# A change to a kernel

A Trainium2 kernel in raw Bass. Each change is traced through the code before it is run; then its result is given, and at the end why.

## The inputs

From the reference program:

~~~python
kernel_name = 'mk_metaformer_d4_conv_nchw256_r4_7f0809'
~~~

The reference program's inputs, by name, type and shape:

~~~text
x: float32 [8, 64, 32, 32]
L0_conv_w_qkv: float32 [768, 64]
L0_conv_w_out: float32 [64, 256]
L0_conv_b_out: float32 [64]
L0_ffn_Wg: float32 [64, 8]
L0_ffn_bg: float32 [8]
L0_ffn_W1: float32 [8, 64, 256]
L0_ffn_b1: float32 [8, 256]
L0_ffn_W2: float32 [8, 256, 64]
L0_ffn_b2: float32 [8, 64]
L1_conv_W: float32 [64, 64]
L1_conv_b: float32 [64]
L1_ffn_gate_w: float32 [64, 8]
L1_ffn_gate_b: float32 [8]
L1_ffn_W1: float32 [8, 64, 128]
L1_ffn_b1: float32 [8, 128]
L1_ffn_W2: float32 [8, 128, 64]
L1_ffn_b2: float32 [8, 64]
L2_conv_ln_w: float32 [64]
L2_conv_ln_b: float32 [64]
L2_conv_skip_scale: float32 [1]
L2_conv_proj_w: float32 [64, 64]
L2_conv_proj_b: float32 [64]
L2_conv_W_in: float32 [8, 66]
L2_conv_conv_w: float32 [48, 1, 3]
L2_conv_conv_b: float32 [48]
L2_conv_dt_bias: float32 [2]
L2_conv_A_log: float32 [2]
L2_conv_D: float32 [2]
L2_conv_rms_w: float32 [16]
L2_conv_W_out: float32 [16, 8]
L2_ffn_Wg: float32 [64, 8]
L2_ffn_bg: float32 [8]
L2_ffn_W1: float32 [8, 64, 256]
L2_ffn_b1: float32 [8, 256]
L2_ffn_W2: float32 [8, 256, 64]
L2_ffn_b2: float32 [8, 64]
L3_conv_w_reduce: float32 [64, 64]
L3_conv_w_span: float32 [9, 64]
L3_conv_gamma: float32 [64]
L3_conv_beta: float32 [64]
L3_ffn_Wr: float32 [64, 8]
L3_ffn_br: float32 [8]
L3_ffn_ln_g: float32 [8, 64]
L3_ffn_ln_b: float32 [8, 64]
L3_ffn_W1: float32 [8, 64, 256]
L3_ffn_b1: float32 [8, 256]
L3_ffn_W2: float32 [8, 256, 64]
L3_ffn_b2: float32 [8, 64]
~~~

## The kernel

This version passes the check below. Parts that the changes do not touch are left out, as marked.

~~~python
from contextlib import ExitStack
import numpy as np
import concourse.bass as bass
from concourse import mybir
FP32 = mybir.dt.float32
BF16 = mybir.dt.bfloat16
ALU = mybir.AluOpType
ACT = mybir.ActivationFunctionType
AX = mybir.AxisListType
B, C, S = 8, 64, 1024
R = 2
P = R * C
Q = B // R
T = 512
NT = Q * S // T
E = 8
TOK = 128
NG = Q * S // TOK
JS = S // TOK
PARTS = 3
GW = PARTS * R * E
SPLIT, DM, DIN, DST, NH, HD = 8, 8, 16, 16, 2, 8
TAPS = 3
# ... lines 24 to 29 stand in the diff
    sizes = [("ident", P), ("center", P), ("mean64", P), ("ones64", P), ("mean16", P),
             ("pairs", P), ("heads", P), ("rank", E), ("eps5", 1), ("eps6", 1), ("ones", P),
             ("l0_wkT", 256), ("l0_wvT", 256), ("l0_wq", 128), ("l0_woT", 128), ("l0_bo", 1),
             ("l1_wT", C), ("l1_b", C)]
# ... lines 34 to 40 stand in the diff
              ("l3_g", E), ("l3_b", E)]
    at, out = 0, {}
    for name, n in sizes:
# ... lines 44 to 49 left out
        self.sem, self.base = sem, 0
    def at(self, n):
        return n + self.base
class Chain:
    def __init__(self, eng, count, start=0):
        self.eng, self.count, self.start, self.n = eng, count, start, 0
    def step(self, ins):
        self.n += 1
        ins.then_inc(self.count.sem, 1)
        self.eng.wait_ge(self.count.sem, self.count.at(self.start + self.n))
def build(nc, x_dram, w_dram, sel_dram, out_dram, stages):
    ctx = ExitStack()
    with ctx:
# ... lines 63 to 65 left out
        def count(name):
            counts.append(Count(ctx.enter_context(nc.semaphore(name))))
            return counts[-1]
        X = sb("X", [P, Q * S])
        XN = sb("XN", [P, Q * S])
# ... lines 71 to 75 left out
        scratch = [nc.dram_tensor(f"scratch_{k}", (B, P, S), FP32, kind="Internal").ap() for k in "zxbc"]
        ys_dram = nc.dram_tensor("scratch_y", (B, P, S), FP32, kind="Internal").ap()
        PS = ctx.enter_context(nc.psum_tensor("PS", [P, 8, T], FP32))
        def w(name, lo=0, hi=None, rows=slice(None)):
            at, n = COLS[name]
            return W[rows, at + lo:at + (n if hi is None else hi)]
        def apart(eng):
            eng.wait_ge(loaded.sem, CREDIT + 64)
        def half(r):
            return slice(r * C, (r + 1) * C)
        class Arena:
            def __init__(self):
                self.used = 0
            def take(self, *shape):
                n = int(np.prod(shape))
                ap = ARENA[:, self.used:self.used + n]
                self.used += n
                assert self.used <= 23600, self.used
                if len(shape) == 2:
                    ap = ap.rearrange("p (a b) -> p a b", b=shape[1])
                if len(shape) == 3:
                    ap = ap.rearrange("p (a b c) -> p a b c", b=shape[1], c=shape[2])
                return ap
# ... lines 99 to 123 left out
        a_b1 = count("a_b1")
        a_b1copy = count("a_b1copy")
        a_ctx = count("a_ctx")
# ... lines 127 to 149 stand in the diff
        b_reduced = count("b_reduced")
        b_total = count("b_total")
        c_bc = count("c_bc")
# ... lines 153 to 169 left out
        m_cleared = count("m_cleared")
        m_dt = count("m_dt")
        m_input = count("m_input")
        m_proj = count("m_proj")
        m_rate = count("m_rate")
        m_silu = count("m_silu")
# ... lines 176 to 181 stand in the diff
        o_mean = count("o_mean")
        o_normed = count("o_normed")
        o_out = count("o_out")
# ... lines 185 to 202 left out
        with nc.Block() as block:
            @block.sync
            def _(sp):
                xv = x_dram.rearrange("(q r) c s -> (r c) q s", r=R)
                for r in range(R):
                    src = x_dram.rearrange("(q r) c s -> r c q s", r=R)[r]
                    sp.dma_start(X[half(r), :].rearrange("c (q s) -> c q s", q=Q), src).then_inc(loaded.sem, 16)
# ... lines 210 to 213 left out
            def _(pool):
                for c in counts:
                    pool.sem_inc(c.sem, CREDIT)
# ... lines 217 to 219 left out
        with nc.Block() as block:
            @block.vector
            def _(dve):
                nc.vector.tensor_copy(IDB[:, :], w("ident")).then_inc(stored.sem, 1)
                dve.wait_ge(stored.sem, stored.at(1))
        def tile(buf, t):
            return buf[:, bass.ds(t * T, T)]
        def layer_norm(dst, src, eps, affine=None):
            a = Arena()
            SQ, LOG, INV, NRM = a.take(2, T), a.take(2, T), a.take(2, T), a.take(2, T)
            with nc.Block() as block:
                @block.tensor
                def _(pe):
                    with pe.Fori(0, NT // 2) as i:
# ... lines 234 to 237 left out
                        for k in range(2):
                            pe.wait_ge(ln_squared.sem, ln_squared.at(i * 2 + (k + 1)))
                            nc.tensor.matmul(PS[:, 2 + k, :], w("mean64"), SQ[:, k, :],
# ... lines 241 to 246 stand in the diff
                            nc.scalar.activation(SQ[:, k, :], PS[:, k, :], ACT.Square)\
                                .then_inc(ln_squared.sem, 1)
                        for k in range(2):
                            act.wait_ge(ln_varied.sem, ln_varied.at(i * 2 + (k + 1)))
                            nc.scalar.activation(LOG[:, k, :], PS[:, 2 + k, :], ACT.Ln, bias=w(eps))\
# ... lines 252 to 257 left out
                def _(dve):
                    with dve.Fori(0, NT // 2) as i:
                        for k in range(2):
                            dve.wait_ge(ln_inverted.sem, ln_inverted.at(i * 2 + (k + 1)))
                            if affine is None:
                                nc.vector.tensor_tensor(tile(dst, i * 2 + k), PS[:, k, :], INV[:, k, :],
                                                        ALU.mult).then_inc(ln_normed.sem, 1)
                            else:
                                nc.vector.tensor_tensor(NRM[:, k, :], PS[:, k, :], INV[:, k, :],
                                                        ALU.mult).then_inc(ln_scaled.sem, 1)
# ... lines 268 to 276 left out
        def gate(layer, over_all):
# ... lines 278 to 281 left out
            PT = a.take(NG, GW // 2).rearrange("p a b -> p (a b)").bitcast(BF16)\
# ... lines 283 to 288 left out
            with nc.Block() as block:
                @block.tensor
                def _(pe):
# ... lines 292 to 297 left out
                    for t in range(NT):
                        if t >= 2:
                            pe.wait_ge(g_rows.sem, g_rows.at(t - 1))
                        bank = PS[0:GW, 2 + t % 2, 0:T // 2].bitcast(BF16)
                        for j in range(T // TOK):
                            last = nc.tensor.transpose(bank[:, j * TOK:(j + 1) * TOK],
                                                       PTW[:, t * (T // TOK) + j, :], IDB[:, :])
# ... lines 305 to 310 stand in the diff
                    nc.scalar.activation(D, D, ACT.Exp).then_inc(g_exp.sem, 1)
                    act.wait_ge(g_cleared.sem, g_cleared.at(1))
                    for t in range(NT):
                        act.wait_ge(g_turned.sem, g_turned.at(t + 1))
                        nc.scalar.copy(WT[0:GW, t * T:(t + 1) * T],
                                       PS[0:GW, 2 + t % 2, 0:T // 2].bitcast(BF16)).then_inc(g_rows.sem, 1)
                @block.gpsimd
                def _(pool):
                    nc.gpsimd.memset(ROWS[:, 0:2 * S], 0.0).then_inc(g_cleared.sem, 1)
# ... lines 320 to 364 left out
        def experts(layer):
# ... lines 366 to 368 left out
            XS, H = a.take(2, T), a.take(2, R * T)
            WB, TMP, SUM = a.take(2, T), a.take(2, T), a.take(2, T)
            with nc.Block() as block:
                @block.sync
                def _(sp):
                    with sp.Fori(0, NT // 2) as i:
                        for k in range(2):
                            sp.wait_ge(e_hidden.sem, e_hidden.at((i * 2 + k) * NB))
                            sp.dma_start(XS[:, k, :], tile(XN, i * 2 + k)).then_inc(e_input.sem, 16)
# ... lines 378 to 410 left out
                def _(act):
                    with act.Fori(0, NT // 2) as i:
                        for k in range(2):
                            t = i * 2 + k
                            for b in range(NB):
                                act.wait_ge(e_hidden.sem, e_hidden.at(t * NB + (b + 1)))
                                nc.scalar.activation(
                                    H[:, b % 2, :], PS[:, (b % 2) * R:(b % 2) * R + R, :].rearrange("p a b -> p (a b)"),
                                    ACT.Gelu, bias=w(layer + "_b1", b, b + 1)).then_inc(e_gelu.sem, 1)
                @block.vector
                def _(dve):
                    with dve.Fori(0, NT // 2) as i:
                        for k in range(2):
                            t = i * 2 + k
                            for e in range(E):
# ... lines 426 to 431 left out
                                nc.vector.scalar_tensor_tensor(
                                    TMP[:, e % 2, :] if e else SUM[:, k, :], PS[:, 4 + e % 2, :],
                                    w(layer + "_b2", e, e + 1), WB[:, e % 2, :],
                                    ALU.add, ALU.mult).then_inc(e_scaled.sem, 1)
# ... lines 436 to 452 left out
            for c in (e_weight, e_wcopy, e_out, e_scaled):
                c.base += NT * E
            e_added.base += NT * (E - 1)
# ... lines 456 to 464 stand in the diff
                    with sp.Fori(0, Q) as q:
                        sp.wait_ge(a_out.sem, a_out.at(q * 2))
                        sp.dma_start(XS, XN[:, bass.ds(q * S, S)]).then_inc(a_input.sem, 16)
                @block.tensor
# ... lines 469 to 531 stand in the diff
                                          start=True, stop=True)
# ... lines 533 to 580 stand in the diff
                            v.scalar_tensor_tensor(xt, PS[:, 4 + h, :], w("l0_bo"), xt, ALU.add, ALU.add)\
                                .then_inc(a_done.sem, 1)
        def similarity():
            a = Arena()
            XS, SQ, RN, XH = a.take(S), a.take(S), a.take(S), a.take(S)
            TT, RL, R2 = a.take(R, JS, C), a.take(R, S), a.take(R, S)
            with nc.Block() as block:
                @block.sync
                def _(sp):
                    with sp.Fori(0, Q) as q:
                        sp.wait_ge(s_mixed.sem, s_mixed.at(q * (JS * R)))
                        sp.dma_start(XS, XN[:, bass.ds(q * S, S)]).then_inc(s_input.sem, 16)
                @block.tensor
                def _(pe):
                    mm = nc.tensor.matmul
                    with pe.Fori(0, Q) as q:
# ... lines 597 to 608 left out
                        def similar(m):
                            for r in range(R):
                                pe.wait_ge(s_relu.sem, s_relu.at(q * (JS * R) + max(m * R + r - 1, 0)))
# ... lines 612 to 615 left out
                        def mix(m):
                            if m == 0:
                                pe.wait_ge(s_tcopy.sem, s_tcopy.at((q + 1) * R))
                            for r in range(R):
                                pe.wait_ge(s_power.sem, s_power.at(q * (JS * R) + (m * R + r + 1)))
# ... lines 621 to 625 left out
                        for m in range(1, JS):
                            similar(m)
                            mix(m - 1)
# ... lines 629 to 634 stand in the diff
                        step = Chain(act, s_root, q * 2).step
                        act.wait_ge(s_chain.sem, s_chain.at(q + 1))
                        step(nc.scalar.activation(SQ, RN, ACT.Ln))
                        step(nc.scalar.activation(SQ, SQ, ACT.Exp, scale=-0.5))
                        for m in range(JS):
                            for r in range(R):
                                act.wait_ge(s_sim.sem, s_sim.at(q * (JS * R) + (m * R + r + 1)))
                                act.wait_ge(s_power.sem, s_power.at(q * (JS * R) + max(m * R + r - 1, 0)))
# ... lines 643 to 646 left out
                def _(dve):
                    v = nc.vector
                    with dve.Fori(0, Q) as q:
# ... lines 650 to 658 left out
                        v.tensor_tensor(XH, XS, SQ, ALU.mult).then_inc(s_unit.sem, 1)
                        for m in range(JS):
                            for r in range(R):
                                dve.wait_ge(s_relu.sem, s_relu.at(q * (JS * R) + (m * R + r + 1)))
                                if m:
                                    dve.wait_ge(s_mixed.sem, s_mixed.at(q * (JS * R) + (m * R + r - 1)))
                                v.tensor_tensor(R2[:, r, :], RL[:, r, :], RL[:, r, :], ALU.mult)\
                                    .then_inc(s_power.sem, 1)
                        dve.wait_ge(s_mixed.sem, s_mixed.at((q + 1) * (JS * R)))
                        for h in range(2):
                            xt = X[:, bass.ds(q * S + h * T, T)]
                            v.tensor_tensor(xt, PS[:, 6 + h, :], xt, ALU.add).then_inc(s_done.sem, 1)
# ... lines 671 to 698 stand in the diff
                    for q in range(Q):
                        for h in range(2):
# ... lines 701 to 729 stand in the diff
                    step(f(EXPA, ABS, ACT.Exp, scale=-1.0))
                    step(f(LN1, EXPA, ACT.Ln, bias=1.0))
# ... lines 732 to 755 stand in the diff
                                         ALU.add, ALU.max))
# ... lines 757 to 762 stand in the diff
            XP, U, ST, Z, YS, LAST = (a.take(2, TM), a.take(3, TM), a.take(3, TM), a.take(2, TM),
                                      a.take(2, TM), a.take(2, DST))
            DXP = a.take(2, TM)
            DT, DEC, CARRY = ROWS[:, 0:S], ROWS[:, S:2 * S], ROWS[:, 2 * S:2 * S + P]
            x_rows = scratch[1].rearrange("b (g p) s -> (b g) p s", p=HD)
            y_rows = ys_dram.rearrange("b (g p) s -> (b g) p s", p=HD)
            for th in range(S // TM):
                now = slice(th * TM, (th + 1) * TM)
                with nc.Block() as block:
# ... lines 772 to 806 left out
                    def _(dve):
                        v = nc.vector
                        dve.wait_ge(c_bc.sem, c_bc.at(4 * 16))
                        with dve.Fori(0, HD // 2) as i:
                            for k in range(2):
# ... lines 812 to 816 left out
                                def scan(n):
# ... lines 818 to 825 left out
                                    v.tensor_tensor_scan(ST[:, j % 3, :], DEC[:, now], U[:, j % 3, :], first,
                                                         ALU.mult, ALU.add).then_inc(c_scan.sem, 1)
# ... lines 828 to 838 left out
                                if th == 0:
                                    dve.wait_ge(c_kept.sem, c_kept.at((p + 1) * DST))
                                    v.tensor_scalar(CARRY[:, bass.ds(p * DST, DST)], LAST[:, k, :], 1.0, None,
                                                    ALU.mult).then_inc(c_carry.sem, 1)
# ... lines 843 to 852 left out
                                    nc.tensor.matmul(PS[:, k, :], w("ident"), Z[:, j % 2, :], start=n == 0,
                                                     stop=n == DST - 1).then_inc(c_sum.sem, 1)
                    @block.scalar
                    def _(act):
                        with act.Fori(0, HD // 2) as i:
                            for k in range(2):
# ... lines 859 to 867 left out
                                nc.scalar.copy(YS[:, k, :], PS[:, k, :]).then_inc(c_ycopy.sem, 1)
# ... lines 869 to 878 left out
        def mamba_gate():
            a = Arena()
            YL, XL, ZL, G, SQ, ROOT, YN = (a.take(R, S) for _ in range(7))
            WO = a.take(C)
            with nc.Block() as block:
# ... lines 884 to 892 left out
                def _(pe):
                    mm = nc.tensor.matmul
                    with pe.Fori(0, Q) as q:
# ... lines 896 to 903 left out
                        for r in range(R):
                            n = q * R + r
                            pe.wait_ge(o_normed.sem, o_normed.at(n + 1))
                            for h in range(2):
                                last = mm(PS[half(r), 4 + h, :], WO, YN[:, r, h * T:(h + 1) * T],
                                          start=True, stop=True)
# ... lines 910 to 915 stand in the diff
                            act.wait_ge(o_gated.sem, o_gated.at(n + 1))
                            nc.scalar.activation(SQ[:, r, :], G[:, r, :], ACT.Square).then_inc(o_squared.sem, 1)
                            act.wait_ge(o_mean.sem, o_mean.at(n + 1))
                            step = Chain(act, o_root, n * 2).step
# ... lines 920 to 924 left out
                def _(dve):
                    v = nc.vector
                    v.tensor_scalar(WO, w("m_wout"), w("m_rms"), None, ALU.mult).then_inc(o_done.sem, 1)
                    with dve.Fori(0, Q) as q:
                        for r in range(R):
# ... lines 930 to 934 left out
                            v.tensor_tensor(G[:, r, :], G[:, r, :], ZL[:, r, :], ALU.mult).then_inc(o_gated.sem, 1)
# ... lines 936 to 945 left out
        def mamba_output():
            with nc.Block() as block:
# ... lines 948 to 953 left out
                            nc.tensor.matmul(PS[:, k, :], w("m_proj"), tile(XN, t), start=True, stop=True)\
                                .then_inc(p_out.sem, 1)
                @block.vector
                def _(dve):
                    with dve.Fori(0, NT // 2) as i:
                        for k in range(2):
                            t = i * 2 + k
                            dve.wait_ge(p_out.sem, p_out.at(t + 1))
                            nc.vector.scalar_tensor_tensor(tile(X, t), PS[:, k, :], w("m_projb"), tile(X, t),
                                                           ALU.add, ALU.add).then_inc(p_done.sem, 1)
        def involution():
            a = Arena()
            RR, RN = a.take(Q * S), a.take(Q * S)
            XP = a.take(PAD, PAD)
            TMP, SUM = a.take(2, T), a.take(2, T)
            TOTAL, NEGM, SS, SD, SCALE, SHIFT = (a.take(1) for _ in range(6))
            ROWS_T = T // IMG
            with nc.Block() as block:
                @block.tensor
                def _(pe):
                    mm = nc.tensor.matmul
# ... lines 975 to 977 left out
                    for src, done in ((TOTAL, 1), (SS, 2)):
                        pe.wait_ge(b_total.sem, b_total.at(done))
                        mm(PS[:, 0, 0:1], w("pairs"), src, start=True, stop=True).then_inc(b_moment.sem, 1)
                @block.scalar
                def _(act):
# ... lines 983 to 987 left out
                    f(RN, RR, ACT.Square, bias=NEGM, accum_out=SS).then_inc(b_total.sem, 1)
                    act.wait_ge(b_moment.sem, b_moment.at(2))
                    f(SD, PS[:, 0, 0:1], ACT.Sqrt, bias=w("eps5")).then_inc(b_total.sem, 1)
# ... lines 991 to 1054 left out
        def fold_gains():
            a = Arena()
            SHIFTED = a.take(E * 2)
            with nc.Block() as block:
# ... lines 1059 to 1065 left out
                def _(dve):
# ... lines 1067 to 1069 left out
                    for e in range(E):
                        v.tensor_scalar(w("L3_w1", e * 256, (e + 1) * 256), w("L3_w1", e * 256, (e + 1) * 256),
                                        w("l3_g", e, e + 1), None, ALU.mult).then_inc(f_done.sem, 1)
# ... lines 1073 to 1096 left out
def packed(inputs):
# ... lines 1098 to 1100 left out
    def put(name, a, rows=slice(None)):
        at, n = COLS[name]
        W[rows, at:at + n] = a.reshape(a.shape[0], n)
    p = _np.arange(P)
    eye = _np.eye(P, dtype=_np.float32)
    same = (p[:, None] // C == p[None, :] // C).astype(_np.float32)
# ... lines 1107 to 1133 left out
    for name, blocks in HIDDEN.items():
# ... lines 1135 to 1138 left out
        put(name + "_b1", g["b1"].reshape(E * blocks, 128).T)
        put(name + "_w2", g["W2"].reshape(E * blocks, 128, C).transpose(1, 0, 2))
        put(name + "_b2", both(g["b2"].T))
    m = {k[8:]: v for k, v in f.items() if k.startswith("L2_conv_")}
    put("m_lnw", both(m["ln_w"][:, None]))
# ... lines 1144 to 1151 stand in the diff
        for r in range(R):
            for s in range(SPLIT):
                wdt[r, s, :, q, q * R + r, s] = m["W_in"][:, 4 * DIN:]
    put("m_wdt", wdt.reshape(P, Q * P))
    put("m_dtb", _np.tile(m["dt_bias"][:, None], (P // NH, 1)))
# ... lines 1157 to 1196 left out
~~~

## The check

Each version is built for the chip and then run in the instruction-level simulator with its race detector on. The run must end, and the outputs must be finite and agree with the reference within bounds. A version can fail by a data race, a semaphore race, a deadlock, NaN or inf, wrong values, a read of memory that it has not written, or a refusal by the build. The simulator fills memory that was never written with NaN and refuses most reads of bytes that still belong to an earlier tile.

## Change 1, to the kernel above

~~~diff
--- before.py
+++ after.py
@@ -24,6 +24,7 @@
 WIN3 = 9
 IMG = 32
 PAD = IMG + 2
+LN_EXP = "natural_log_exp_and_others"
 CREDIT = 2
 HIDDEN = {"L0": 2, "L1": 1, "L2": 2, "L3": 2}
 def columns():
@@ -34,7 +35,7 @@
     for name, blocks in HIDDEN.items():
         sizes += [(name + "_wg", R * E), (name + "_bg", E), (name + "_w1", E * blocks * 128),
                   (name + "_w2", E * blocks * C), (name + "_b1", E * blocks), (name + "_b2", E)]
-    sizes += [("m_lnw", 1), ("m_lnb", 1), ("m_win", 4 * P), ("m_cw", TAPS * 3 * DIN),
+    sizes += [("m_lnw", 1), ("m_lnb", 1), ("m_win", 4 * P), ("m_cw", TAPS * 3),
               ("m_cb", 3), ("m_wdt", Q * P), ("m_dtb", 1), ("m_alog", 1), ("m_d", 1),
               ("m_rms", 1), ("m_wout", C), ("m_skip", 1), ("m_proj", P), ("m_projb", 1),
               ("i_wr", P), ("i_ws", WIN3 * P), ("i_gamma", 1), ("i_beta", 1),
@@ -127,23 +128,19 @@
         a_ctxcopy = count("a_ctxcopy")
         a_done = count("a_done")
         a_exp = count("a_exp")
-        a_gn = count("a_gn")
-        a_gnt = count("a_gnt")
-        a_gntcopy = count("a_gntcopy")
         a_input = count("a_input")
         a_inv = count("a_inv")
         a_k = count("a_k")
-        a_kt = count("a_kt")
         a_maxed = count("a_maxed")
         a_mt = count("a_mt")
         a_mtcopy = count("a_mtcopy")
-        a_ones = count("a_ones")
         a_out = count("a_out")
-        a_row = count("a_row")
-        a_rowcopy = count("a_rowcopy")
         a_sums = count("a_sums")
         a_turned = count("a_turned")
         a_xt = count("a_xt")
+        a_xturned = count("a_xturned")
+        a_pt = count("a_pt")
+        a_gt = count("a_gt")
         b_chain = count("b_chain")
         b_cleared = count("b_cleared")
         b_moment = count("b_moment")
@@ -176,6 +173,8 @@
         m_soft = count("m_soft")
         m_stored = [count(f"m_stored{k}") for k in range(2)]
         m_taps = count("m_taps")
+        m_raw = count("m_raw")
+        m_conv = count("m_conv")
         o_done = count("o_done")
         o_gated = count("o_gated")
         o_input = [count(f"o_input{k}") for k in range(2)]
@@ -241,6 +240,7 @@
                                              start=True, stop=True).then_inc(ln_varied.sem, 1)
                 @block.scalar
                 def _(act):
+                    act.preload_act_table_set(LN_EXP)
                     with act.Fori(0, NT // 2) as i:
                         for k in range(2):
                             act.wait_ge(ln_centered.sem, ln_centered.at(i * 2 + (k + 1)))
@@ -305,6 +305,7 @@
                         last.then_inc(g_turned.sem, 1)
                 @block.scalar
                 def _(act):
+                    act.preload_act_table_set(LN_EXP)
                     act.wait_ge(g_exp.sem, g_exp.at(1))
                     if over_all:
                         nc.scalar.activation(EX, EX, ACT.Exp).then_inc(g_exp.sem, 1)
@@ -456,9 +457,12 @@
             e_fold.base += NT
         def linear_attention():
             a = Arena()
-            XS, PT, XT = a.take(S), a.take(JS, 256), a.take(JS, R, C + 1)
-            NM, ROW, RS, GN, GNT = a.take(2), a.take(256), a.take(2), a.take(2, C), a.take(256)
-            CT, B1S, MT = a.take(2, P), a.take(2, C), a.take(C)
+            XS, PC, PT, XT = a.take(S), a.take(2, S), a.take(R, JS, 2 * P), a.take(JS, R, C)
+            NM, SUM, GT, CT = a.take(2 * R), a.take(2 * R), a.take(2 * P), a.take(2 * R, P)
+            B1S, MT = a.take(2 * R, C), a.take(C)
+            NU = 2 * R
+            def wide(bank, n=2):
+                return PS[:, bank:bank + n, :].rearrange("p a b -> p (a b)")
             with nc.Block() as block:
                 @block.sync
                 def _(sp):
@@ -469,63 +473,61 @@
                 def _(pe):
                     mm = nc.tensor.matmul
                     with pe.Fori(0, Q) as q:
+                        def k_of(u):
+                            r, b = divmod(u, 2)
+                            pe.wait_ge(a_exp.sem, a_exp.at(q * NU + max(u - 1, 0)))
+                            for h in range(2):
+                                last = mm(PS[:, 2 * (u % 2) + h, :], w("l0_wkT", b * P, (b + 1) * P, half(r)),
+                                          XS[half(r), h * T:(h + 1) * T], start=True, stop=True)
+                            last.then_inc(a_k.sem, 1)
+                        def turn(u):
+                            pe.wait_ge(a_exp.sem, a_exp.at(q * NU + (u + 1)))
+                            pe.wait_ge(a_pt.sem, a_pt.at(q * NU + u))
+                            for j in range(JS):
+                                last = nc.tensor.transpose(PS[:, 4 + j // 4, (j % 4) * TOK:(j % 4 + 1) * TOK],
+                                                           PC[:, u % 2, j * TOK:(j + 1) * TOK], w("ident"))
+                            last.then_inc(a_turned.sem, 1)
                         pe.wait_ge(a_input.sem, a_input.at((q + 1) * 16))
                         pe.wait_ge(a_done.sem, a_done.at(q * 2))
+                        k_of(0)
+                        k_of(1)
                         for j in range(JS):
-                            last = nc.tensor.transpose(PS[:, 4 + j // 4, (j % 4) * TOK:(j % 4 + 1) * TOK],
+                            last = nc.tensor.transpose(PS[:, 6 + j // 4, (j % 4) * TOK:(j % 4 + 1) * TOK],
                                                        XS[:, j * TOK:(j + 1) * TOK], w("ident"))
-                        last.then_inc(a_turned.sem, 1)
+                        last.then_inc(a_xturned.sem, 1)
+                        turn(0)
+                        k_of(2)
+                        turn(1)
+                        k_of(3)
+                        turn(2)
+                        turn(3)
+                        pe.wait_ge(a_xt.sem, a_xt.at(q + 1))
+                        pe.wait_ge(a_pt.sem, a_pt.at((q + 1) * NU))
+                        for j in range(JS):
+                            for r in range(R):
+                                last = mm(PS[half(r), 6, 0:2 * P], XT[:, j, r, :], PT[:, r, j, :],
+                                          start=j == 0, stop=j == JS - 1)
+                        last.then_inc(a_sums.sem, 1)
+                        pe.wait_ge(a_gt.sem, a_gt.at(q + 1))
                         for r in range(R):
-                            n = q * R + r
                             for b in range(2):
-                                pe.wait_ge(a_maxed.sem, a_maxed.at(n * 2 + b))
-                                for h in range(2):
-                                    last = mm(PS[:, h, :], w("l0_wkT", b * P, (b + 1) * P, half(r)),
-                                              XS[half(r), h * T:(h + 1) * T], start=True, stop=True)
-                                last.then_inc(a_k.sem, 1)
-                            pe.wait_ge(a_maxed.sem, a_maxed.at((n + 1) * 2))
-                            for b in range(2):
-                                last = mm(PS[r * C:r * C + 1, 6, b * P:(b + 1) * P], NM[:, b:b + 1], w("ident"),
-                                          start=True, stop=True)
-                            last.then_inc(a_row.sem, 1)
-                            pe.wait_ge(a_rowcopy.sem, a_rowcopy.at(n + 1))
-                            for j in range(JS):
-                                pe.wait_ge(a_exp.sem, a_exp.at(n * JS + max(j - 1, 0)))
-                                mm(PS[:, 2 + j % 2, 0:256], XS[half(r), j * TOK:(j + 1) * TOK],
-                                   w("l0_wkT", 0, 256, half(r)), start=True, stop=False)
-                                mm(PS[:, 2 + j % 2, 0:256], w("ones", 0, P, slice(r * C, r * C + 1)),
-                                   ROW[r * C:r * C + 1, :], start=False, stop=True).then_inc(a_kt.sem, 1)
-                            pe.wait_ge(a_exp.sem, a_exp.at((n + 1) * JS))
-                            pe.wait_ge(a_xt.sem, a_xt.at(q + 1))
-                            for b in range(2):
-                                for j in range(JS):
-                                    last = mm(PS[:, 7, b * (C + 1):(b + 1) * (C + 1)],
-                                              PT[:, j, b * P:(b + 1) * P], XT[:, j, r, :],
-                                              start=j == 0, stop=j == JS - 1)
-                            last.then_inc(a_sums.sem, 1)
-                            apart(pe)
-                            pe.wait_ge(a_gn.sem, a_gn.at(n + 1))
-                            for b in range(2):
-                                last = nc.tensor.transpose(PS[0:C, 0, b * P:(b + 1) * P], GN[:, b, :], w("ident"))
-                            last.then_inc(a_gnt.sem, 1)
-                            pe.wait_ge(a_gntcopy.sem, a_gntcopy.at(n + 1))
-                            for b in range(2):
-                                last = mm(PS[:, 1, b * P:(b + 1) * P], w("l0_wvT", b * P, (b + 1) * P, slice(0, C)),
-                                          GNT[0:C, b * P:(b + 1) * P], start=True, stop=True)
-                            last.then_inc(a_ctx.sem, 1)
-                            pe.wait_ge(a_ctxcopy.sem, a_ctxcopy.at(n + 1))
-                            for b in range(2):
-                                last = mm(PS[:, 6, b * C:(b + 1) * C], CT[:, b, :], w("l0_woT", b * C, (b + 1) * C),
-                                          start=True, stop=True)
-                            last.then_inc(a_b1.sem, 1)
-                            pe.wait_ge(a_b1copy.sem, a_b1copy.at(n + 1))
-                            for b in range(2):
-                                last = mm(PS[half(r), 2, 0:C], w("l0_wq", b * C, (b + 1) * C), B1S[:, b, :],
+                                u = r * 2 + b
+                                last = mm(PS[:, 7 - 2 * r, b * P:(b + 1) * P], w("l0_wvT", b * P, (b + 1) * P, half(r)),
+                                          GT[half(r), b * P:(b + 1) * P], start=True, stop=True)
+                        last.then_inc(a_ctx.sem, 1)
+                        pe.wait_ge(a_ctxcopy.sem, a_ctxcopy.at((q + 1) * R))
+                        for u in range(NU):
+                            last = mm(PS[:, 6, u * C:(u + 1) * C], CT[:, u, :],
+                                      w("l0_woT", (u % 2) * C, (u % 2 + 1) * C), start=True, stop=True)
+                        last.then_inc(a_b1.sem, 1)
+                        pe.wait_ge(a_b1copy.sem, a_b1copy.at(q + 1))
+                        for b in range(2):
+                            for r in range(R):
+                                last = mm(PS[half(r), 7, 0:C], w("l0_wq", b * C, (b + 1) * C), B1S[:, r * 2 + b, :],
                                           start=b == 0, stop=b == 1)
-                            last.then_inc(a_mt.sem, 1)
-                            if r == R - 1:
-                                apart(pe)
-                            pe.wait_ge(a_mtcopy.sem, a_mtcopy.at(n + 1))
+                        last.then_inc(a_mt.sem, 1)
+                        apart(pe)
+                        pe.wait_ge(a_mtcopy.sem, a_mtcopy.at(q + 1))
                         for h in range(2):
                             for r in range(R):
                                 last = mm(PS[half(r), 4 + h, :], MT[half(r), :], XS[half(r), h * T:(h + 1) * T],
@@ -533,48 +535,56 @@
                             last.then_inc(a_out.sem, 1)
                 @block.scalar
                 def _(act):
+                    act.preload_act_table_set(LN_EXP)
                     with act.Fori(0, Q) as q:
-                        for r in range(R):
-                            for j in range(JS):
-                                act.wait_ge(a_kt.sem, a_kt.at((q * R + r) * JS + (j + 1)))
-                                nc.scalar.activation(PT[:, j, :], PS[:, 2 + j % 2, 0:256], ACT.Exp)\
-                                    .then_inc(a_exp.sem, 1)
+                        for u in range(NU):
+                            act.wait_ge(a_maxed.sem, a_maxed.at(q * NU + (u + 1)))
+                            act.wait_ge(a_turned.sem, a_turned.at(q * NU + max(u - 1, 0)))
+                            if u == 0:
+                                act.wait_ge(a_b1copy.sem, a_b1copy.at(q))
+                            nc.scalar.activation(PC[:, u % 2, :], wide(2 * (u % 2)), ACT.Exp,
+                                                 bias=NM[:, u:u + 1], accum_out=SUM[:, u:u + 1])\
+                                .then_inc(a_exp.sem, 1)
+                            if u == 1:
+                                act.wait_ge(a_xturned.sem, a_xturned.at(q + 1))
+                                nc.scalar.copy(XT, wide(6).rearrange("p (j r c) -> p j r c", r=R, c=C))\
+                                    .then_inc(a_xt.sem, 1)
                 @block.vector
                 def _(dve):
                     v = nc.vector
-                    v.memset(XT[:, :, :, C:C + 1], 1.0).then_inc(a_ones.sem, 1)
-                    dve.wait_ge(a_ones.sem, a_ones.at(1))
                     with dve.Fori(0, Q) as q:
-                        dve.wait_ge(a_turned.sem, a_turned.at(q + 1))
-                        v.tensor_copy(XT[:, :, :, 0:C],
-                                      PS[:, 4:6, :].rearrange("p a (j r c) -> p (a j) r c", r=R, c=C))\
-                            .then_inc(a_xt.sem, 1)
+                        def maximum(u):
+                            dve.wait_ge(a_k.sem, a_k.at(q * NU + (u + 1)))
+                            v.tensor_reduce(NM[:, u:u + 1], wide(2 * (u % 2)), AX.X, ALU.max, negate=True)\
+                                .then_inc(a_maxed.sem, 1)
+                        def keep(u):
+                            r, b = divmod(u, 2)
+                            dve.wait_ge(a_turned.sem, a_turned.at(q * NU + (u + 1)))
+                            v.tensor_copy(PT[:, r, :, b * P:(b + 1) * P],
+                                          wide(4).rearrange("p (j d) -> p j d", d=P)).then_inc(a_pt.sem, 1)
+                        maximum(0)
+                        maximum(1)
+                        for u in range(NU):
+                            keep(u)
+                            if u + 2 < NU:
+                                maximum(u + 2)
+                        dve.wait_ge(a_exp.sem, a_exp.at((q + 1) * NU))
+                        v.reciprocal(SUM, SUM).then_inc(a_inv.sem, 1)
+                        dve.wait_ge(a_sums.sem, a_sums.at(q + 1))
+                        v.tensor_copy(GT, PS[:, 6, 0:2 * P]).then_inc(a_gt.sem, 1)
+                        dve.wait_ge(a_ctx.sem, a_ctx.at(q + 1))
                         for r in range(R):
-                            n = q * R + r
-                            for b in range(2):
-                                dve.wait_ge(a_k.sem, a_k.at(n * 2 + (b + 1)))
-                                v.tensor_reduce(NM[:, b:b + 1], PS[:, 0:2, :].rearrange("p a b -> p (a b)"),
-                                                AX.X, ALU.max, negate=True).then_inc(a_maxed.sem, 1)
-                            dve.wait_ge(a_row.sem, a_row.at(n + 1))
-                            v.tensor_copy(ROW[r * C:r * C + 1, :], PS[r * C:r * C + 1, 6, 0:256])\
-                                .then_inc(a_rowcopy.sem, 1)
-                            dve.wait_ge(a_sums.sem, a_sums.at(n + 1))
-                            G = PS[:, 7, 0:2 * (C + 1)].rearrange("p (b c) -> p b c", b=2)
-                            v.reciprocal(RS, G[:, :, C]).then_inc(a_inv.sem, 1)
-                            dve.wait_ge(a_inv.sem, a_inv.at(n + 1))
-                            v.tensor_tensor(GN, G[:, :, 0:C], RS.unsqueeze(2).to_broadcast([P, 2, C]), ALU.mult)\
-                                .then_inc(a_gn.sem, 1)
-                            dve.wait_ge(a_gnt.sem, a_gnt.at(n + 1))
-                            v.tensor_copy(GNT[0:C, :], PS[0:C, 0, 0:256]).then_inc(a_gntcopy.sem, 1)
-                            dve.wait_ge(a_ctx.sem, a_ctx.at(n + 1))
-                            v.tensor_tensor(CT, PS[:, 1, 0:256].rearrange("p (b d) -> p b d", b=2),
+                            v.tensor_tensor(CT[:, 2 * r:2 * r + 2, :],
+                                            PS[:, 7 - 2 * r, 0:2 * P].rearrange("p (b d) -> p b d", b=2),
                                             w("heads").unsqueeze(1).to_broadcast([P, 2, P]), ALU.mult)\
                                 .then_inc(a_ctxcopy.sem, 1)
-                            dve.wait_ge(a_b1.sem, a_b1.at(n + 1))
-                            v.tensor_copy(B1S, PS[:, 6, 0:2 * C].rearrange("p (b c) -> p b c", b=2))\
-                                .then_inc(a_b1copy.sem, 1)
-                            dve.wait_ge(a_mt.sem, a_mt.at(n + 1))
-                            v.tensor_copy(MT[half(r), :], PS[half(r), 2, 0:C]).then_inc(a_mtcopy.sem, 1)
+                        dve.wait_ge(a_b1.sem, a_b1.at(q + 1))
+                        dve.wait_ge(a_inv.sem, a_inv.at(q + 1))
+                        v.tensor_tensor(B1S, PS[:, 6, 0:NU * C].rearrange("p (b c) -> p b c", b=NU),
+                                        SUM.unsqueeze(2).to_broadcast([P, NU, C]), ALU.mult)\
+                            .then_inc(a_b1copy.sem, 1)
+                        dve.wait_ge(a_mt.sem, a_mt.at(q + 1))
+                        v.tensor_copy(MT, PS[:, 7, 0:C]).then_inc(a_mtcopy.sem, 1)
                         for h in range(2):
                             dve.wait_ge(a_out.sem, a_out.at(q * 2 + (h + 1)))
                             xt = X[:, bass.ds(q * S + h * T, T)]
@@ -629,6 +639,7 @@
                         mix(JS - 1)
                 @block.scalar
                 def _(act):
+                    act.preload_act_table_set(LN_EXP)
                     with act.Fori(0, Q) as q:
                         act.wait_ge(s_input.sem, s_input.at((q + 1) * 16))
                         nc.scalar.activation(SQ, XS, ACT.Square).then_inc(s_squared.sem, 1)
@@ -671,28 +682,26 @@
         TM = T
         def mamba_project():
             a = Arena()
-            XS, WK, OUT = a.take(S + TAPS - 1), a.take(TAPS, 3 * P), a.take(2, S)
+            XS, RAW, ACC, OUT = a.take(S), a.take(2, S + TAPS - 1), a.take(2, S), a.take(2, S)
             ABS, EXPA, LN1, POS, A = a.take(S), a.take(S), a.take(S), a.take(S), a.take(1)
             DT, DEC = ROWS[:, 0:S], ROWS[:, S:2 * S]
-            NU = R * 4
+            UNITS = [(r, k) for r in range(R) for k in (1, 2, 3, 0)]
+            NU, NC = len(UNITS), R * 3
             with nc.Block() as block:
                 @block.sync
                 def _(sp):
-                    sp.wait_ge(m_cleared.sem, m_cleared.at(1))
                     with sp.Fori(0, Q) as q:
                         sp.wait_ge(m_proj.sem, m_proj.at(q * NU))
-                        sp.dma_start(XS[:, TAPS - 1:], XN[:, bass.ds(q * S, S)]).then_inc(m_input.sem, 16)
-                        for r in range(R):
-                            for k in range(4):
-                                u = r * 4 + k
-                                sp.wait_ge(m_silu.sem, m_silu.at(q * NU + (u + 1)))
-                                sp.dma_start(scratch[k][bass.ds(q * R + r, 1), :, :].rearrange("a p s -> (a p) s"),
-                                             OUT[:, u % 2, :]).then_inc(m_stored[u % 2].sem, 16)
+                        sp.dma_start(XS, XN[:, bass.ds(q * S, S)]).then_inc(m_input.sem, 16)
+                        for u, (r, k) in enumerate(UNITS):
+                            sp.wait_ge(m_silu.sem, m_silu.at(q * NU + (u + 1)))
+                            sp.dma_start(scratch[k][bass.ds(q * R + r, 1), :, :].rearrange("a p s -> (a p) s"),
+                                         OUT[:, u % 2, :]).then_inc(m_stored[u % 2].sem, 16)
                     for k in range(2):
                         sp.wait_ge(m_stored[k].sem, m_stored[k].at(Q * NU // 2 * 16))
                 @block.gpsimd
                 def _(pool):
-                    nc.gpsimd.memset(XS[:, 0:TAPS - 1], 0.0).then_inc(m_cleared.sem, 1)
+                    nc.gpsimd.memset(RAW[:, :, 0:TAPS - 1], 0.0).then_inc(m_cleared.sem, 1)
                 @block.tensor
                 def _(pe):
                     mm = nc.tensor.matmul
@@ -701,29 +710,19 @@
                             last = mm(PS[:, 4 + h, :], w("m_wdt", q * P, (q + 1) * P),
                                       XN[:, q * S + h * T:q * S + (h + 1) * T], start=q == 0, stop=q == Q - 1)
                     last.then_inc(m_dt.sem, 1)
-                    pe.wait_ge(m_taps.sem, m_taps.at(TAPS))
                     with pe.Fori(0, Q) as q:
                         pe.wait_ge(m_input.sem, m_input.at((q + 1) * 16))
-                        for r in range(R):
-                            for k in range(4):
-                                u = r * 4 + k
-                                pe.wait_ge(m_silu.sem, m_silu.at(q * NU + max(u - 1, 0)))
-                                for h in range(2):
-                                    out = PS[:, 2 * (u % 2) + h, :]
-                                    if k == 0:
-                                        last = mm(out, w("m_win", 0, P, half(r)),
-                                                  XS[half(r), TAPS - 1 + h * T:TAPS - 1 + (h + 1) * T],
-                                                  start=True, stop=True)
-                                    else:
-                                        for tap in range(TAPS):
-                                            last = mm(out, WK[half(r), tap, (k - 1) * P:k * P],
-                                                      XS[half(r), tap + h * T:tap + (h + 1) * T],
-                                                      start=tap == 0, stop=tap == TAPS - 1)
-                                last.then_inc(m_proj.sem, 1)
+                        for u, (r, k) in enumerate(UNITS):
+                            pe.wait_ge(m_raw.sem, m_raw.at(q * NU + (u - 1)))
+                            for h in range(2):
+                                last = mm(PS[:, 2 * (u % 2) + h, :], w("m_win", k * P, (k + 1) * P, half(r)),
+                                          XS[half(r), h * T:(h + 1) * T], start=True, stop=True)
+                            last.then_inc(m_proj.sem, 1)
                 @block.scalar
                 def _(act):
                     f = nc.scalar.activation
                     dt_psum = PS[:, 4:6, :].rearrange("p a b -> p (a b)")
+                    act.preload_act_table_set(LN_EXP)
                     act.wait_ge(m_dt.sem, m_dt.at(1))
                     step = Chain(act, m_soft).step
                     step(f(ABS, dt_psum, ACT.Abs, bias=w("m_dtb")))
@@ -732,24 +731,37 @@
                     step(f(A, w("m_alog"), ACT.Exp))
                     act.wait_ge(m_rate.sem, m_rate.at(3))
                     f(DEC, DT, ACT.Exp, scale=A).then_inc(m_soft.sem, 1)
+                    act.wait_ge(m_cleared.sem, m_cleared.at(1))
+                    def silu(q, u):
+                        r, k = UNITS[u]
+                        act.wait_ge(m_stored[u % 2].sem, m_stored[u % 2].at((q * (NU // 2) + u // 2) * 16))
+                        if k:
+                            act.wait_ge(m_conv.sem, m_conv.at(q * NC + (r * 3 + k)))
+                            f(OUT[:, u % 2, :], ACC[:, (r * 3 + k - 1) % 2, :], ACT.Silu,
+                              bias=w("m_cb", k - 1, k)).then_inc(m_silu.sem, 1)
+                        else:
+                            act.wait_ge(m_proj.sem, m_proj.at(q * NU + (u + 1)))
+                            f(OUT[:, u % 2, :], PS[:, 2 * (u % 2):2 * (u % 2) + 2, :].rearrange("p a b -> p (a b)"),
+                              ACT.Silu).then_inc(m_silu.sem, 1)
+                    act.preload_act_table(ACT.Silu)
                     with act.Fori(0, Q) as q:
-                        for r in range(R):
-                            for k in range(4):
-                                u = r * 4 + k
+                        for u, (r, k) in enumerate(UNITS):
+                            if k:
+                                n = r * 3 + k - 1
                                 act.wait_ge(m_proj.sem, m_proj.at(q * NU + (u + 1)))
-                                act.wait_ge(m_stored[u % 2].sem, m_stored[u % 2].at((q * (NU // 2) + u // 2) * 16))
-                                bias = w("m_cb", k - 1, k) if k else 0.0
-                                f(OUT[:, u % 2, :], PS[:, 2 * (u % 2):2 * (u % 2) + 2, :].rearrange("p a b -> p (a b)"),
-                                  ACT.Silu, bias=bias).then_inc(m_silu.sem, 1)
+                                act.wait_ge(m_conv.sem, m_conv.at(q * NC + max(n - 1, 0)))
+                                f(RAW[:, n % 2, TAPS - 1:], PS[:, 2 * (u % 2):2 * (u % 2) + 2, :]
+                                  .rearrange("p a b -> p (a b)"), ACT.Copy).then_inc(m_raw.sem, 1)
+                                if k > 1:
+                                    silu(q, u - 1)
+                            else:
+                                silu(q, u - 1)
+                                silu(q, u)
+                                act.wait_ge(m_silu.sem, m_silu.at(q * NU + (u + 1)))
+                                act.sem_inc(m_raw.sem, 1)
                 @block.vector
                 def _(dve):
                     v = nc.vector
-                    for tap in range(TAPS):
-                        cw = w("m_cw", tap * 3 * DIN, (tap + 1) * 3 * DIN).rearrange("p (k f) -> p k f", f=DIN)
-                        v.tensor_tensor(WK[:, tap, :].rearrange("p (k s f) -> p k s f", s=SPLIT, f=DIN),
-                                        w("m_win", P).rearrange("p (k s f) -> p k s f", s=SPLIT, f=DIN),
-                                        cw.unsqueeze(2).to_broadcast([P, 3, SPLIT, DIN]), ALU.mult)\
-                            .then_inc(m_taps.sem, 1)
                     dve.wait_ge(m_soft.sem, m_soft.at(1))
                     step = Chain(dve, m_rate).step
                     step(v.tensor_scalar(POS, PS[:, 4:6, :].rearrange("p a b -> p (a b)"), w("m_dtb"), 0.0,
@@ -757,6 +769,26 @@
                     dve.wait_ge(m_soft.sem, m_soft.at(4))
                     step(v.tensor_tensor(DT, POS, LN1, ALU.add))
                     step(v.tensor_scalar(A, A, -1.0, None, ALU.mult))
+                    with dve.Fori(0, Q) as q:
+                        for u, (r, k) in enumerate(UNITS):
+                            if k == 0:
+                                continue
+                            n = r * 3 + k - 1
+                            raw, acc = RAW[:, n % 2, :], ACC[:, n % 2, :]
+                            dve.wait_ge(m_raw.sem, m_raw.at(q * NU + (u + 1)))
+                            dve.wait_ge(m_silu.sem, m_silu.at(q * NU + max(u - 1, 0)))
+                            step = Chain(dve, m_taps, (q * NC + n) * (TAPS - 1)).step
+                            for tap in range(TAPS):
+                                cw = w("m_cw", (k - 1) * TAPS + tap, (k - 1) * TAPS + tap + 1)
+                                if tap == 0:
+                                    step(v.tensor_scalar(acc, raw[:, 0:S], cw, None, ALU.mult))
+                                else:
+                                    ins = v.scalar_tensor_tensor(acc, raw[:, tap:tap + S], cw, acc,
+                                                                 ALU.mult, ALU.add)
+                                    if tap < TAPS - 1:
+                                        step(ins)
+                                    else:
+                                        ins.then_inc(m_conv.sem, 1)
         def mamba_scan():
             a = Arena()
             BT, CT = a.take(DST, TM), a.take(DST, TM)
@@ -910,6 +942,7 @@
                             last.then_inc(o_out.sem, 1)
                 @block.scalar
                 def _(act):
+                    act.preload_act_table_set(LN_EXP)
                     with act.Fori(0, Q) as q:
                         for r in range(R):
                             n = q * R + r
@@ -1144,8 +1177,7 @@
     put("m_lnb", both(m["ln_b"][:, None]))
     win = _np.stack([diagonal(m["W_in"][:, k * DIN:(k + 1) * DIN], SPLIT) for k in range(4)], 1)
     put("m_win", both(win))
-    cw = m["conv_w"][:, 0, :].T.reshape(1, TAPS * 3 * DIN)
-    put("m_cw", _np.tile(cw, (P, 1)))
+    put("m_cw", _np.tile(m["conv_w"].reshape(3, DIN, TAPS).transpose(1, 0, 2).reshape(DIN, -1), (SPLIT, 1)))
     put("m_cb", _np.tile(m["conv_b"].reshape(3, DIN).T, (SPLIT, 1)))
     wdt = _np.zeros((R, SPLIT, DM, Q, B, SPLIT, NH), _np.float32)
     for q in range(Q):
~~~

### Trace

1. Hunks in order.
- `LN_EXP` is added, and `m_cw` shrinks to 9 columns.
- Counts: `a_xturned`, `a_pt`, `a_gt`, `m_raw`, `m_conv` are added, seven `a_` counts go.
- Table preloads open the ScalarE stream in `layer_norm`, `gate`, `similarity`, `mamba_gate`.
- `linear_attention`: new PC, PT, XT, NM, SUM, GT, CT, B1S. K goes to banks 0-3, its transposes to 4-5, x transposes to 6-7, sums to 6, context to 7 and 5.
- `mamba_project`: projection to PSUM, ScalarE copy to RAW, VectorE taps into ACC, Silu into OUT.
- `packed`: new `m_cw` layout.

2. Space. Attention takes 1024+2048+4096+1024+4+4+256+512+256+64 = 9288 words. Mamba takes 1024+2052+2048+2048+4096+1 = 11269. Both are far under 23600. W shrinks.

3. Preloads. `preload_act_table_set` and `preload_act_table` touch no tensor. The Trainium skill, "ScalarE: Activation LUTs", names the set `natural_log_exp_and_others` and says the back end places a load before any activation that needs one. Whether the builder accepts these two calls is not decided by the printed lines.

4. Banks 0-3 in attention, NU = 4. Can `k_of(u)` overwrite a pair still being read? At q=0, `k_of(2)` waits `a_exp` ≥ 1, the Exp of unit 0, which waited `a_maxed` ≥ 1. `k_of(3)` waits ≥ 2. At q=1, `k_of(0)` and `k_of(1)` wait ≥ 4, all Exps of q=0; at q=3 they wait 12. VectorE's max precedes the Exp, so the two never read a bank at the same time.

5. PC and banks 4-5. Exp u writes `PC[:, u % 2]` after `a_turned` ≥ 4q+u-1, which is `turn(u-2)` complete; u=0,1 wait 4q. `turn(u)` waits `a_pt` ≥ 4q+u, so `keep(u-1)` has left banks 4-5. `turn(0)` at q=1 stands behind `a_done` ≥ 2, the last readers of those banks. Is PT free for `keep(0)` at q+1? The sums of q completed before `a_sums`, which VectorE waited on earlier. Closed.

6. Deadlock? VectorE runs max0, max1, keep0, max2, keep1, max3, keep2, keep3. PE runs k0, k1, x transposes, turn0, k2, turn1, k3, turn2, turn3. turn1 needs keep0 (after turn0) and exp1; max2 needs k2, issued before turn1. Exp2 needs turn0 and max2; Exp3 needs turn1 and max3. No cycle forms.

7. Banks 6, 7, 5. The sums into bank 6 wait `a_xt` ≥ q+1, so the ScalarE copy of banks 6-7 has ended. Two groups interleave, on partitions 0-63 and 64-127. The Trainium skill, "PSUM — Partial Sum Buffer", states that groups in different quadrants of a bank are independent, and warns about two row tiles writing one bank. The context matmuls use row halves r=0 and r=1 and go to `7 - 2 * r`, banks 7 and 5: separate banks. Bank 5 is free since `a_pt` ≥ 4(q+1). The four bank-6 matmuls after `a_ctxcopy` ≥ 2(q+1) each start and stop alone, and the GT copy of bank 6 ended before `a_gt`. Bank 7 is rewritten after `a_b1copy`. The final matmuls into bank 4+h from two row halves write different quadrants. The next x transposes into 6-7 follow `a_done`.

8. SUM and NM. `v.reciprocal(SUM, SUM)` waits `a_exp` ≥ 4(q+1); the B1S multiply waits `a_inv` ≥ q+1, ordering the same-engine read. Exp at q+1, u=0, waits `a_b1copy` ≥ q+1 before writing SUM again. NM is rewritten at q+1 after VectorE waited for all four Exps. XT is rewritten after `a_xturned`, later in PE order than the sums.

9. Values. Sums give GT[c, (b d)] = Σ x·exp(k). The context matmul gives [e, d], masked by `heads`. With CT as lhsT the bank-6 result has d on partitions, block u, so 1/SUM[d, u] scales the right axis. `l0_wvT` is now read on `half(1)`; its packing is left out.

10. Mamba counts. `UNITS` is k = 1,2,3,0 twice, NU = 8, NC = 6. `m_raw` rises once per unit: copies at u=0,1,2,4,5,6, `sem_inc` at u=3,7. Silu order is 0,1,2,3,…,7. PE waits `m_raw` ≥ 8q+u-1, the reader of unit u-2. At q=0, u=0 the target is base-1; the code carries `CREDIT = 2` per count, so it is 1 if the base is the credit (lines left out). For u=5 the target 4 follows `silu(3)`, through `act.wait_ge(m_silu…)` before the `sem_inc`. Closed.

11. Is that `sem_inc` ordered with the earlier copy increments? At u=3 `silu(2)` waits `m_conv` ≥ 3, which needs `m_raw` ≥ 3. So all three copies have counted before the sequencer adds the fourth, and each value has one source.

12. RAW. Slot n%2, n = 0,1,2,3,4,5 for u = 0,1,2,4,5,6. The copy waits `m_conv` ≥ 6q+n-1, convolution n-2 done; n=0,1 wait 6q. The two pad columns are zeroed by GpSimd, ScalarE waits `m_cleared`, and VectorE reads after `m_raw`. Nothing writes the pad later.

13. ACC. Convolution n overwrites the slot read by the Silu of n-2. The wait is `m_silu` ≥ 8q+u-1, Silus 0..u-2 done.
- u=2, n=2: needs silu(0), has 1.
- u=4, n=3: needs silu(1), has 3.
- u=5, n=4: needs silu(2), has 4.
- u=6, n=5: needs silu(4), has 5.
- u=0,1 at q≥1 wait 8q.
All hold. ScalarE issues copy(u) and then silu(u-1); VectorE at u needs only silu(u-2), already issued, so no cycle. `m_taps` starts at (6q+n)·2 with two steps per unit, ending at 48.

14. XS, OUT, banks. The reload waits `m_proj` ≥ 8q. Silu waits `m_stored[u % 2]` ≥ (4q+u//2)·16, and the next store on that slot cannot issue before this Silu. Removed waits: `m_cleared` on SP (XS has no pad now) and `m_taps` on PE (WK is gone). The dt banks 4-5 are untouched by the loop.

15. Weights and operands. `conv_w` (48,1,3) becomes [f, k·3+tap], tiled 8 times to 128 rows, matching output partitions (s f) and the index `(k - 1) * TAPS + tap`. `raw[:, tap:tap + S]` keeps the old shift. Each VectorE instruction has at most one PSUM input, and its SBUF inputs start on partition 0. All transposes are fp32.

16. Weighing. No traced pair is unordered and no wait is unmet. The riskiest new access is PE's rewrite of banks 2-3 at u=5 behind a sequencer increment, closed by `act.wait_ge(m_silu.sem, m_silu.at(q * NU + (u + 1)))`. What remains open is the builder's handling of the preloads and the packing of `l0_wvT`. The forecast is a pass.

Verdict before the run: it passes the check (chance of passing: 66 in 100).

### Result

The version passed the check.

## Why change 1 passed

A near version failed with a data race:

~~~text
PsumBankConflict: PSUM bank conflict (core 0): PE WRITE(PS) and the earlier PE WRITE(PS) both use PSUM bank 7, partitions 0-31, and nothing orders them: the earlier instruction is PE instruction #82 and engine PE is only synchronized with PE instructions through #80. PSUM collision: two Tensor Engine matmuls from different row tiles (stationary operands at SBUF partitions 0 and 64, tiling mode 64x128) write the same PSUM bank quadrant (partitions 0-127 and 0-127) without ordering. The PE array runs different row tiles of one tiling mode concurrently; on trn2 this is NRT error 1004 (PSUM_COLLISION) at 4 or more fp32 columns per matmul and silently wrong sums at 1-2 columns.
[cut]
~~~

From that version to this one:

~~~diff
--- before.py
+++ after.py
@@ -513,8 +513,8 @@
                             for b in range(2):
                                 u = r * 2 + b
-                                last = mm(PS[:, 7, u * P:(u + 1) * P], w("l0_wvT", b * P, (b + 1) * P, half(r)),
+                                last = mm(PS[:, 7 - 2 * r, b * P:(b + 1) * P], w("l0_wvT", b * P, (b + 1) * P, half(r)),
                                           GT[half(r), b * P:(b + 1) * P], start=True, stop=True)
                         last.then_inc(a_ctx.sem, 1)
-                        pe.wait_ge(a_ctxcopy.sem, a_ctxcopy.at(q + 1))
+                        pe.wait_ge(a_ctxcopy.sem, a_ctxcopy.at((q + 1) * R))
                         for u in range(NU):
                             last = mm(PS[:, 6, u * C:(u + 1) * C], CT[:, u, :],
@@ -574,7 +574,9 @@
                         v.tensor_copy(GT, PS[:, 6, 0:2 * P]).then_inc(a_gt.sem, 1)
                         dve.wait_ge(a_ctx.sem, a_ctx.at(q + 1))
-                        v.tensor_tensor(CT, PS[:, 7, :].rearrange("p (b d) -> p b d", b=NU),
-                                        w("heads").unsqueeze(1).to_broadcast([P, NU, P]), ALU.mult)\
-                            .then_inc(a_ctxcopy.sem, 1)
+                        for r in range(R):
+                            v.tensor_tensor(CT[:, 2 * r:2 * r + 2, :],
+                                            PS[:, 7 - 2 * r, 0:2 * P].rearrange("p (b d) -> p b d", b=2),
+                                            w("heads").unsqueeze(1).to_broadcast([P, 2, P]), ALU.mult)\
+                                .then_inc(a_ctxcopy.sem, 1)
                         dve.wait_ge(a_b1.sem, a_b1.at(q + 1))
                         dve.wait_ge(a_inv.sem, a_inv.at(q + 1))
~~~

The weakest place was the context matmuls in `linear_attention`. Their stationary operand `w("l0_wvT", b * P, (b + 1) * P, half(r))` starts at SBUF partition 0 for r = 0 and at 64 for r = 1, while each output covers all 128 partitions. No wait stands between the four matmuls. The rule, given both in the message and in the Trainium skill, "PSUM — Partial Sum Buffer", is that two TensorE writes from different row tiles of one tiling mode must not share a bank quadrant unordered; disjoint columns do not help.

The near version wrote all four blocks to `PS[:, 7, u * P:(u + 1) * P]`. Its message names bank 7, stationary operands at partitions 0 and 64, and outputs on partitions 0-127; the pair, #82 and a later write, is one block of r = 0 and one of r = 1. This version writes `PS[:, 7 - 2 * r, b * P:(b + 1) * P]`: r = 0 to bank 7, r = 1 to bank 5.

Bank 5 is free there, since PE has passed `a_pt.at((q + 1) * NU)`, the last `keep` copy out of banks 4-5. The mask multiply now runs once per bank, so `a_ctxcopy` rises twice per q and PE waits `(q + 1) * R`. A chip run: not run.

The trace in hindsight. Step 7 decided it: "`7 - 2 * r`, banks 7 and 5: separate banks", the very choice the near version lacked, with bank 5 freed by `a_pt` ≥ 4(q+1), a wait that the diff between the two leaves unchanged. "All transposes are fp32" in step 15 holds only for the changed code: the untouched transposes in `gate` are BF16. Steps 3, 9 and 10 rested on unprinted matter: the builder's two preload calls, the packing of `l0_wvT` on `half(1)`, and the base of each count against `CREDIT`. The pass settles all three for the build and the simulator: the calls were accepted, the values agreed, and the wait `m_raw.at(q * NU + (u - 1))` at q = 0, u = 0 was met.

To carry over. When a change puts matmuls back to back whose stationary operands start on different partition halves, list the bank and quadrants each output covers. Outputs from different row tiles of one tiling mode need different banks or quadrants, or a wait or an explicit drain between them; different columns of one bank are not enough.
